# A change to a kernel

A Trainium2 kernel in Tile. Each change is traced through the code before it is run; then its result is given, and at the end why.

## The inputs

From the reference program:

~~~python
kernel_name = 'mk_conv_preact_d4_conv_nhwc96_7db3f0'
~~~

The reference program's inputs, by name, type and shape:

~~~text
x: float32 [8, 48, 48, 96]
L0_conv_in_proj_w: float32 [384, 96]
L0_conv_conv_w: float32 [192, 1, 3, 3]
L0_conv_conv_b: float32 [192]
L0_conv_x_proj_weight: float32 [4, 38, 192]
L0_conv_dt_projs_weight: float32 [4, 192, 6]
L0_conv_dt_projs_bias: float32 [4, 192]
L0_conv_A_logs: float32 [768, 16]
L0_conv_Ds: float32 [768]
L0_conv_out_norm_w: float32 [192]
L0_conv_out_norm_b: float32 [192]
L0_conv_out_proj_w: float32 [96, 192]
L1_conv_W1: float32 [384, 96]
L1_conv_b1: float32 [384]
L1_conv_W2: float32 [96, 384]
L1_conv_b2: float32 [96]
L1_conv_coef: float32 [384, 3]
L2_conv_in_w: float32 [4, 96, 384]
L2_conv_conv_w: float32 [4, 192, 4]
L2_conv_conv_b: float32 [4, 192]
L2_conv_xproj_w: float32 [4, 192, 38]
L2_conv_dt_w: float32 [4, 6, 192]
L2_conv_dt_b: float32 [4, 192]
L2_conv_A_log: float32 [4, 192, 16]
L2_conv_Dp: float32 [4, 192]
L2_conv_outp_w: float32 [4, 192, 96]
L2_conv_out_w: float32 [384, 96]
L2_conv_out_b: float32 [96]
L3_conv_in_proj_w: float32 [384, 96]
L3_conv_conv_w: float32 [192, 1, 3, 3]
L3_conv_conv_b: float32 [192]
L3_conv_x_proj_w: float32 [4, 38, 192]
L3_conv_dt_projs_w: float32 [4, 192, 6]
L3_conv_dt_projs_b: float32 [4, 192]
L3_conv_A_logs: float32 [768, 16]
L3_conv_Ds: float32 [768]
L3_conv_ln_g: float32 [192]
L3_conv_ln_b: float32 [192]
L3_conv_out_proj_w: float32 [96, 192]
~~~

## The kernel

This version passes the check below. Parts that the changes do not touch are left out, as marked.

~~~python
from contextlib import ExitStack
import numpy as np
import concourse.bass as bass
import concourse.tile as tile
from concourse import mybir
from concourse._compat import with_exitstack
F32 = mybir.dt.float32
AF = mybir.ActivationFunctionType
ALU = mybir.AluOpType
PSUM = bass.MemoryType.PSUM
DRAM = bass.MemoryType.DRAM
H, W, C = 48, 48, 96
L = H * W
DH = 96
NS = 16
NK = 4
R = 6
NBC = 2 * NS + R
P = 128
SEG = 48
BLKS = [(0, 10), (10, 10), (20, 10), (30, 10), (40, 8)]
BMAX = 480
NG = 8
UP = 96
# ... lines 25 to 27 left out
ON_POOL = (3,)
DIRS_SS = [(False, False), (True, False), (False, True), (True, True)]
DIRS_L2 = [(False, False), (False, True), (True, False), (True, True)]
def seq(t, col):
    if len(t.shape) == 2:
        return t.rearrange("p (h w) -> p w h" if col else "p (h w) -> p h w", w=W)
    return t.rearrange("p a (h w) -> p a w h" if col else "p a (h w) -> p a h w", w=W)
def rows(t, n):
    return t[:, :n].rearrange("p (r s) -> p r s", s=SEG)
class Block:
    def __init__(self, job, k, blk, first, last, rev):
        self.job, self.k, self.blk, self.first, self.last, self.rev = job, k, blk, first, last, rev
        self.r0, self.nr = BLKS[blk]
        self.n = self.nr * SEG
@with_exitstack
def vss_stack_kernel(ctx: ExitStack, tc: tile.TileContext, i: dict, out: bass.AP):
    nc = tc.nc
    nb = i["x"].shape[0]
    ctx.enter_context(tc.manual_schedule())
    const = ctx.enter_context(tc.tile_pool(name="const", bufs=1))
    dram = ctx.enter_context(tc.tile_pool(name="dram", bufs=1, space=DRAM))
    small = ctx.enter_context(tc.tile_pool(name="small", bufs=2))
    def images(name):
        return [dram.tile([C, L], F32, tag=f"{name}{b}", name=f"{name}{b}") for b in range(nb)]
    x1, x2, x3 = images("x1"), images("x2"), images("x3")
    def weights(pool, names):
        w = {}
        for name in names:
            shape = list(i[name].shape)
# ... lines 57 to 63 stand in the diff
    nc.gpsimd.memset(ones, 1.0 / (2 * DH))
    mean = const.tile([DH, DH], F32, tag="mean", name="mean")
    nc.gpsimd.memset(mean, 1.0 / (2 * DH))
    def negexp(a):
        nc.scalar.activation(a, a, AF.Exp)
        nc.scalar.mul(a, a, -1.0)
    def broadcast(pool, name):
        n = i[name].shape[1]
        t = pool.tile([DH, n], F32, tag=f"w_{name}", name=f"w_{name}")
        nc.sync.dma_start(t, i[name].to_broadcast([DH, n]))
        return t
    def group_norm(x, into, psum):
        st = small.tile([C, 6, nc.vector.BN_STATS_DIM], F32, tag="st", name="st")
        for n in range(6):
            nc.vector.bn_stats(st[:, n, :], x[:, 8 * n:8 * n + 8, :])
            if n % 2:
                yield
        mv = small.tile([C, 2], F32, tag="mv", name="mv")
        nc.vector.bn_aggr(mv, st)
        yield
        pm = psum()
        nc.tensor.matmul(pm[:C, :1], lhsT=wc["gmat"], rhs=mv[:, 0:1], start=True, stop=True)
        yield
        gm = small.tile([C, 1], F32, tag="gm", name="gm")
        nc.vector.tensor_copy(gm, pm[:C, :1])
        dev = small.tile([C, 1], F32, tag="dev", name="dev")
# ... lines 90 to 98 stand in the diff
        rs = small.tile([C, 1], F32, tag="rs", name="rs")
        nc.scalar.activation(rs, pv[:C, :1], AF.Sqrt, bias=eps5[:C])
        yield
        nc.vector.reciprocal(rs, rs)
        shift = small.tile([C, 1], F32, tag="shift", name="shift")
        nc.vector.scalar_tensor_tensor(shift, gm, -1.0, rs, ALU.mult, ALU.mult)
        yield
        for r0, nr in BLKS:
            nc.scalar.activation(into(r0, nr), x[:, r0:r0 + nr, :], AF.Identity, bias=shift, scale=rs)
            yield
    def scans(dirs, restart, a, pools, ps, stage1, diag, done, side):
# ... lines 110 to 130 stand in the diff
            o = pools["dbu"].tile([P, 3, BMAX], F32, tag="dbu", name="dbu")
# ... lines 132 to 146 stand in the diff
            da = ps("da", 3)
            das[t, g] = da
            nc.scalar.activation(da[:, :b.n], b.got[half][:, g, 0, :], AF.Exp, scale=a[:, b.k, ci:ci + 1])
        def scan(t, g):
            b, half, sg = groups[t]
            n = b.n
            ci = half * 12 + sg * 3 + g
            if g == 0:
                hs[t] = pools["h"].tile([P, 3, BMAX], F32, tag="h", name="h")
            init = 0.0 if b.first or restart else carry[:, ci:ci + 1]
            o, da, db = hs[t][:, g, :n], das.pop((t, g))[:, :n], dbus[t][:, g, :n]
            if b.rev:
                o, da, db = o[:, ::-1], da[:, ::-1], db[:, ::-1]
            nc.vector.tensor_tensor_scan(o, da, db, init, ALU.mult, ALU.add)
        def keep(t):
            b, half, sg = groups[t]
            if b.last or restart:
                return
            ci = half * 12 + sg * 3
            at = 0 if b.rev else b.n - 1
            nc.scalar.copy(carry[:, ci:ci + 3], hs[t][:, :, at])
        def make_hc(t):
# ... lines 169 to 180 stand in the diff
                nc.tensor.matmul(y[32 * g:32 * g + 32, :n], lhsT=wc["red"], rhs=hc[:, g, :n],
                                 start=(sg == 0), stop=(sg == 3 and diag is None))
            if sg == 3:
                if diag is not None:
                    nc.tensor.matmul(y[:DH, :n], lhsT=diag[:, b.k, half, :], rhs=b.ub[:, half, :n], start=False, stop=True)
                later.setdefault(at + 1, []).append(lambda: follow(b, half, at + 1))
# ... lines 187 to 253 stand in the diff
    def scan_pools(stack):
        def pool(name, bufs, **kw):
            return stack.enter_context(tc.tile_pool(name=name, bufs=bufs, **kw))
# ... lines 257 to 286 stand in the diff
        def pool(name, bufs, **kw):
            return stack.enter_context(tc.tile_pool(name=name, bufs=bufs, **kw))
        wt, big, zp, lnp, xio = pool("wt", 1), pool("big", 3), pool("z", 2), pool("ln", 2), pool("xio", 2)
        zdr = pool("zdr", 3, space=DRAM)
        w = weights(wt, [f"{l}_{n}" for n in ("in", "cb", "xp", "dtb", "a", "d", "nw", "nb", "out")])
        dtw = wt.tile([NBC, NK, 2, DH], F32, tag="dtw", name="dtw")
        nc.sync.dma_start(dtw[2 * NS:], i[f"{l}_dtw"])
        a = w[f"{l}_a"]
        negexp(a)
        dsum = wt.tile([DH, 2], F32, tag="dsum", name="dsum")
        nc.vector.tensor_reduce(dsum, w[f"{l}_d"], mybir.AxisListType.X, ALU.add)
        taps = broadcast(wt, f"{l}_cw").rearrange("p (t e) -> p t e", t=9)
        nc.vector.tensor_mul(taps, taps, w[f"{l}_in"][:, :2 * DH].unsqueeze(1).to_broadcast([DH, 9, 2 * DH]))
        wnb = wt.tile([DH, 2, C], F32, tag="wnb", name="wnb")
        for half in range(2):
            nc.scalar.activation(wnb[:, half, :], w[f"{l}_out"][:, half, :], AF.Identity, scale=w[f"{l}_nb"][:, half:half + 1])
        xpad = wt.tile([C, H + 2, W + 2], F32, tag="xpad", name="xpad")
        nc.gpsimd.memset(xpad, 0.0)
        us, yss, zs = {}, {}, {}
        def side_psum():
# ... lines 307 to 314 stand in the diff
            for r0, nr in BLKS:
                n = nr * SEG
                for half in range(2):
                    pu = side_psum()
                    for slot in range(7):
                        for tap in ((0, 1), (2, 3), (4,), (5,), (6,), (7,), (8,))[slot]:
                            dy, dx = tap // 3, tap % 3
                            nc.tensor.matmul(pu[:DH, :n], lhsT=taps[:, tap, half * DH:(half + 1) * DH],
# ... lines 323 to 329 stand in the diff
                    s = slice(r0 * W, r0 * W + n)
# ... lines 331 to 338 stand in the diff
            for r0, nr in BLKS:
                n = nr * SEG
                s = slice(r0 * W, r0 * W + n)
                pm = side_psum()
                for half in range(2):
                    nc.tensor.matmul(pm[:DH, :n], lhsT=mean, rhs=y[:, half, s], start=(half == 0), stop=(half == 1))
                yield
                yc = y[:, :, s]
                nc.vector.tensor_sub(yc, yc, pm[:DH, :n].unsqueeze(1).to_broadcast([DH, 2, n]))
                yield
                sq = lnp.tile([DH, 2, BMAX], F32, tag="sq", name="sq", bufs=1)
                nc.scalar.activation(sq[:, :, :n], yc, AF.Square)
                yield
                pv = side_psum()
                for c in range(n // CH):
                    for half in range(2):
                        nc.tensor.matmul(pv[:CH, c:c + 1], lhsT=sq[:, half, c * CH:(c + 1) * CH], rhs=ones,
                                         start=(half == 0), stop=(half == 1))
                yield
                nc.vector.tensor_copy(var[:, r0 * W // CH:(r0 * W + n) // CH], pv[:CH, :n // CH])
                yield
            nc.scalar.activation(var, var, AF.Sqrt, bias=eps5[:CH])
            yield
            nc.vector.reciprocal(var, var)
            yield
# ... lines 364 to 370 stand in the diff
                pr = side_psum()
                for c in range(n // CH):
                    at = r0 * W // CH + c
                    nc.tensor.matmul(pr[:DH, c * CH:(c + 1) * CH], lhsT=var[:, at:at + 1].to_broadcast([CH, DH]),
                                     rhs=wc["ident"], start=True, stop=True)
                yield
                for half in range(2):
                    nc.vector.scalar_tensor_tensor(y[:, half, s], y[:, half, s], w[f"{l}_nw"][:, half:half + 1], pr[:DH, :n],
                                                   ALU.mult, ALU.mult)
                yield
                nc.gpsimd.tensor_mul(y[:, :, s], y[:, :, s], z[:, :, :n])
                po = side_psum()
                for half in range(2):
                    nc.tensor.matmul(po[:C, :n], lhsT=wnb[:, half, :], rhs=z[:, half, :n], start=(half == 0), stop=False)
                yield
                for half in range(2):
                    nc.tensor.matmul(po[:C, :n], lhsT=w[f"{l}_out"][:, half, :], rhs=y[:, half, s],
                                     start=False, stop=(half == 1))
                yield
                nc.vector.tensor_add(xi[:, :n], xi[:, :n], po[:C, :n])
                nc.sync.dma_start(xout[b][:, s], xi[:, :n])
# ... lines 392 to 397 stand in the diff
                    yield
# ... lines 399 to 439 stand in the diff
                yss[b.job] = big.tile([DH, 2, L], F32, tag="big", name="ysum")
            ysum = yss[b.job][:, half]
            if b.k == 0:
                s = slice(b.r0 * W, b.r0 * W + n)
                nc.vector.scalar_tensor_tensor(ysum[:, s], us[b.job][:, half, s], dsum[:, half:half + 1], y[:DH, :n],
                                               ALU.mult, ALU.add)
            else:
                o = seq(ysum, dirs[b.k][0])[:, b.r0:b.r0 + b.nr, :]
# ... lines 448 to 453 stand in the diff
            pass
        scans(dirs, False, a, pools, ps, stage1, None, done, side)
        for _ in post(nb - 1):
            pass
        stack.close()
    def lines(xin, xout):
        stack = ExitStack()
# ... lines 461 to 481 stand in the diff
                    nc.tensor.matmul(p[:DH, :C], lhsT=wl["l2_outpt"][:, k, half, :], rhs=wl["l2_out"][:, k, :],
                                     start=True, stop=True)
                    nc.scalar.copy(wo[:, k, half, :], p[:DH, :C])
        pad = 3
        xpads = []
        for n in range(2):
            t = wt.tile([C, H + 2 * pad, W + 2 * pad], F32, tag=f"xpad{n}", name=f"xpad{n}")
# ... lines 489 to 501 stand in the diff
            if col:
                xp = xp.rearrange("p h w -> p w h")
# ... lines 504 to 552 stand in the diff
            n = b.n
            if half == 0:
                gated[b] = gp.tile([DH, 2, BMAX], F32, tag="gated", name="gated")
            nc.vector.tensor_mul(gated[b][:, half, :n], b.zb[:, half, :n], y[:DH, :n])
            if half == 0:
                return []
            got = {}
            def project():
                got["o"] = ps("s1", 2)
                t = gated.pop(b)
                for h in range(2):
                    nc.tensor.matmul(got["o"][:C, :n], lhsT=wo[:, b.k, h, :], rhs=t[:, h, :n], start=(h == 0), stop=(h == 1))
            def add():
                xv = seq(xs[b.job], dirs[b.k][0])[:, b.r0:b.r0 + b.nr, :]
                v = rows(got["o"][:C], n)
                if b.k == 0:
                    nc.vector.scalar_tensor_tensor(xv, v, w["l2_outb"], xv, ALU.add, ALU.add)
                else:
# ... lines 571 to 583 stand in the diff
        stack.close()
    def spectral(xin, xout):
        stack = ExitStack()
        def pool(name, bufs, **kw):
            return stack.enter_context(tc.tile_pool(name=name, bufs=bufs, **kw))
        wt, xpool, xnp, img, row, pp = (pool("wt", 1), pool("x", 2), pool("xn", 1), pool("img", 4), pool("row", 2),
                                        pool("ps", 1, space=PSUM))
        def ps(tag, bufs):
            return pp.tile([P, 512], F32, tag=tag, name=f"ps_{tag}", bufs=bufs)
        w = weights(wt, ("l1_w1", "l1_w1h", "l1_b1", "l1_w2", "l1_b2", "l1_coef", "upt", "downt"))
        coef, w2 = w["l1_coef"], w["l1_w2"]
        w2q = wt.tile([P, NM, C], F32, tag="w2q", name="w2q")
        w2l = wt.tile([P, NM, C], F32, tag="w2l", name="w2l")
        c01 = wt.tile([P, NM], F32, tag="c01", name="c01")
        nc.vector.tensor_mul(c01, coef[:, :, 1], w["l1_b1"])
        nc.vector.tensor_add(c01, c01, coef[:, :, 0])
        for m in range(NM):
            nc.vector.tensor_scalar(w2q[:, m, :], w2[:, m, :], coef[:, m, 2:3], None, ALU.mult)
            nc.vector.tensor_scalar(w2l[:, m, :], w2[:, m, :], coef[:, m, 1:2], None, ALU.mult)
        wlin = wt.tile([C, C], F32, tag="wlin", name="wlin")
        p = ps("a", 3)
        for m in range(NM):
            nc.tensor.matmul(p[:C, :C], lhsT=w["l1_w1h"][:, m, :], rhs=w2l[:, m, :], start=(m == 0), stop=(m == NM - 1))
        nc.scalar.copy(wlin, p[:C, :C])
        p = ps("a", 3)
        for m in range(NM):
            nc.tensor.matmul(p[:C, :1], lhsT=w2[:, m, :], rhs=c01[:, m:m + 1], start=(m == 0), stop=(m == NM - 1))
        bias = wt.tile([C, 1], F32, tag="bias", name="bias")
        nc.vector.tensor_add(bias, p[:C, :1], w["l1_b2"])
        def load(b):
            x = xpool.tile([C, L], F32, tag="x", name="x")
            nc.sync.dma_start(x, xin[b])
            return x
        nxt = load(0)
        for b in range(nb):
            x = nxt
            if b + 1 < nb:
                nxt = load(b + 1)
            xn = xnp.tile([C, L], F32, tag="xn", name="xn")
            for _ in group_norm(seq(x, False), lambda r0, nr: seq(xn, False)[:, r0:r0 + nr, :], lambda: ps("a", 3)):
                pass
            xr = seq(xn, False)
            xt = img.tile([H, W, C], F32, tag="img", name="xt")
            for w0 in range(0, W, 5):
                nw = min(5, W - w0)
                pt = ps("a", 3)
                for j in range(nw):
                    nc.tensor.transpose(pt[:H, j * C:(j + 1) * C], xr[:, :, w0 + j], wc["ident"])
                nc.scalar.copy(xt[:, w0:w0 + nw, :].rearrange("p a c -> p (a c)"), pt[:H, :nw * C])
            up = [img.tile([W, C, UP // 2], F32, tag="img", name=f"up{n}") for n in range(2)]
            for c0 in range(0, C, 5):
                ncs = min(5, C - c0)
                pu = ps("a", 3)
                for j in range(ncs):
                    nc.tensor.matmul(pu[:W, j * UP:(j + 1) * UP], lhsT=xt[:, :, c0 + j], rhs=w["upt"],
                                     start=True, stop=True)
                v = pu[:W, :ncs * UP].rearrange("p (c h) -> p c h", h=UP)
                nc.scalar.copy(up[0][:, c0:c0 + ncs, :], v[:, :, :UP // 2])
                nc.vector.tensor_copy(up[1][:, c0:c0 + ncs, :], v[:, :, UP // 2:])
# ... lines 643 to 645 left out
            def widen(n):
                h0, nh = rows5[n]
                px = ps("a", 3)
                for j in range(nh):
                    hh = h0 + j
                    nc.tensor.matmul(px[:C, j * UP:(j + 1) * UP], lhsT=up[hh // (UP // 2)][:, :, hh % (UP // 2)],
                                     rhs=w["upt"], start=True, stop=True)
                xus[n] = row.tile([C, 5 * UP], F32, tag="xu", name="xu")
                nc.vector.tensor_copy(xus[n][:, :nh * UP], px[:C, :nh * UP])
            def hidden(n):
                m5 = rows5[n][1] * UP
                hqs[n] = row.tile([P, NM, 5 * UP], F32, tag="hq", name="hq")
                for m in range(NM):
                    ph = ps("h", 3)
                    nc.tensor.matmul(ph[:, :m5], lhsT=w["l1_w1"][:, m * P:(m + 1) * P], rhs=xus[n][:, :m5],
                                     start=True, stop=True)
                    nc.scalar.activation(hqs[n][:, m, :m5], ph[:, :m5], AF.Square, bias=w["l1_b1"][:, m:m + 1])
            def narrow(n):
                h0, nh = rows5[n]
                xu, hq = xus.pop(n), hqs.pop(n)
                py = ps("y", 2)
# ... lines 667 to 675 left out
            last = len(rows5) - 1
            for n in range(-1, last + 2):
                if n + 1 <= last:
                    widen(n + 1)
                if 0 <= n <= last:
# ... lines 681 to 683 left out
            yh = img.tile([UP, C, W], F32, tag="img", name="yh")
            for c0 in range(0, C, 10):
                ncs = min(10, C - c0)
                pd = ps("a", 3)
                for j in range(ncs):
                    c = c0 + j
                    nc.tensor.matmul(pd[:UP, j * W:(j + 1) * W], lhsT=ym[c // (C // 2)][:, :, c % (C // 2)],
                                     rhs=w["downt"], start=True, stop=True)
                nc.scalar.copy(yh[:, c0:c0 + ncs, :].rearrange("p c w -> p (c w)"), pd[:UP, :ncs * W])
            for w0 in range(0, W, 10):
                nw = min(10, W - w0)
                po = ps("a", 3)
                for j in range(nw):
                    nc.tensor.matmul(po[:C, j * H:(j + 1) * H], lhsT=yh[:, :, w0 + j], rhs=w["downt"],
                                     start=True, stop=True)
                xv = seq(x, True)[:, w0:w0 + nw, :]
                nc.vector.scalar_tensor_tensor(xv, rows(po[:C], nw * H), bias, xv, ALU.add, ALU.add)
            nc.sync.dma_start(xout[b], x)
        stack.close()
    ss2d("l0", i["x"], x1)
    spectral(x1, x2)
    lines(x2, x3)
    ss2d("l3", x3, out)
def _halves(a):
    a = a.reshape(*a.shape[:-1], 2, DH)
# ... lines 709 to 717 stand in the diff
    f = np.arange(-lo, lo + 1)
    wave = np.cos(2 * np.pi * ((n[:, None] - n[None, :]) % UP)[..., None] * f / UP)
    up = 2.0 / UP * wave.sum(-1)[:, ::2]
    edge = np.where(np.abs(f) == lo, 0.5, 1.0)
    down = 1.0 / UP * (wave * edge).sum(-1)[::2, :]
    return np.float32(up.T), np.float32(down.T)
def _layouts(v):
    x = v["x"]
    d = {"x": x.transpose(0, 3, 1, 2).reshape(x.shape[0], C, L)}
    for l, p, names in (
        ("l0", "L0_conv_", ("x_proj_weight", "dt_projs_weight", "dt_projs_bias", "out_norm_w", "out_norm_b")),
        ("l3", "L3_conv_", ("x_proj_w", "dt_projs_w", "dt_projs_b", "ln_g", "ln_b")),
    ):
        xp, dtw, dtb, nw, nb = (v[p + n] for n in names)
        d[f"{l}_in"] = v[p + "in_proj_w"].T
        d[f"{l}_cw"] = v[p + "conv_w"].reshape(2 * DH, 9).T.reshape(1, -1)
        d[f"{l}_cb"] = _halves(v[p + "conv_b"])
        d[f"{l}_xp"] = _bc_first(xp.reshape(NK, NBC, 2, DH).transpose(3, 0, 2, 1))
        d[f"{l}_dtw"] = dtw.reshape(NK, 2, DH, R).transpose(3, 0, 1, 2)
        d[f"{l}_dtb"] = _halves(dtb)
        d[f"{l}_a"] = _per_chunk(v[p + "A_logs"])
        d[f"{l}_d"] = _halves(v[p + "Ds"].reshape(NK, 2 * DH)).transpose(0, 2, 1)
        d[f"{l}_nw"] = _halves(nw)
# ... lines 741 to 747 stand in the diff
    d["l2_dtw"] = v[p + "dt_w"].reshape(NK, R, 2, DH).transpose(1, 0, 2, 3)
    d["l2_dtb"] = _halves(v[p + "dt_b"])
    d["l2_a"] = _per_chunk(v[p + "A_log"])
    d["l2_d"] = _halves(v[p + "Dp"])
    d["l2_outpt"] = v[p + "outp_w"].reshape(NK, 2, DH, C).transpose(3, 0, 1, 2)
    d["l2_out"] = v[p + "out_w"].reshape(NK, C, C).transpose(1, 0, 2)
    d["l2_outb"] = v[p + "out_b"].reshape(C, 1)
    p = "L1_conv_"
    d["l1_w1"] = v[p + "W1"].T
    d["l1_w1h"] = v[p + "W1"].reshape(NM, P, C).transpose(1, 0, 2)
    d["l1_b1"] = v[p + "b1"].reshape(NM, P).T
    d["l1_w2"] = v[p + "W2"].T.reshape(NM, P, C).transpose(1, 0, 2)
    d["l1_b2"] = v[p + "b2"].reshape(C, 1)
    d["l1_coef"] = v[p + "coef"].reshape(NM, P, 3).transpose(1, 0, 2)
# ... lines 762 to 770 stand in the diff
    from concourse.bass_utils import run_bass_kernel_spmd
    arrays = {f"in_{k}_dram": a for k, a in _layouts({k: np.asarray(a) for k, a in inputs.items()}).items()}
    nc = bacc.Bacc("TRN2", target_bir_lowering=False, num_devices=1)
    ins = {k[3:-5]: nc.dram_tensor(k, a.shape, mybir.dt.from_np(a.dtype), kind="ExternalInput").ap()
           for k, a in arrays.items()}
    nb = arrays["in_x_dram"].shape[0]
    out = nc.dram_tensor("out_0_dram", (nb, C, L), F32, kind="ExternalOutput").ap()
    with tile.TileContext(nc) as tc:
        vss_stack_kernel(tc, ins, out)
    r = run_bass_kernel_spmd(nc, [arrays], core_ids=[0])
    y = r.results[0]["out_0_dram"]
    return np.ascontiguousarray(y.reshape(nb, C, H, W).transpose(0, 2, 3, 1))
~~~

## The check

Each version is built for the chip and then run in the instruction-level simulator with its race detector on. The run must end, and the outputs must be finite and agree with the reference within bounds. A version can fail by a data race, a semaphore race, a deadlock, NaN or inf, wrong values, a read of memory that it has not written, or a refusal by the build. The simulator fills memory that was never written with NaN and refuses most reads of bytes that still belong to an earlier tile. Tile gives a tile its slot at its first write; tiles of one tag take their slots in the order in which the code first writes them, while other ready work may be reordered; a deadlock over slots is found when the kernel is built. The race detector takes semaphore waits and drains, with what follows from them, as order. Queue order serves between TensorE's matmuls and transposes, except in the row-tile case below; on another engine it does not order a compute instruction's write after an earlier compute instruction's read, whatever the distance. It also counts as data races, when nothing orders them, two engines on one PSUM bank and 32-partition quadrant, reads included; two matmuls from different row tiles of one tiling mode into one bank and quadrant; and two Pool instructions in which different Q7 cores both read or both write the same 16 partitions, the cores being counted from each operand's start partition. A wait on an engine's compute instruction covers its earlier compute instructions. Most reads of SBUF or PSUM bytes last written under another tensor's name are refused, padding included.

## Change 1, to the kernel above

~~~diff
--- before.py
+++ after.py
@@ -57,7 +57,7 @@
             w[name] = pool.tile(shape, F32, tag=f"w_{name}", name=f"w_{name}")
             nc.sync.dma_start(w[name], i[name])
         return w
-    wc = weights(const, ("gmat", "ident", "red", "selb"))
+    wc = weights(const, ("gmat", "ident", "red"))
     eps5 = const.tile([P, 1], F32, tag="eps5", name="eps5")
     nc.gpsimd.memset(eps5, 1e-5)
     ones = const.tile([DH, 1], F32, tag="ones", name="ones")
@@ -90,9 +90,8 @@
         nc.vector.tensor_sub(dev, mv[:, 0:1], gm)
         nc.vector.tensor_mul(dev, dev, dev)
         nc.vector.tensor_add(dev, dev, mv[:, 1:2])
-        yield
-        yield
-        yield
+        for _ in range(7):
+            yield
         pv = psum()
         nc.tensor.matmul(pv[:C, :1], lhsT=wc["gmat"], rhs=dev, start=True, stop=True)
         yield
@@ -110,21 +109,26 @@
         blocks = [Block(job, k, blk, n == 0, n == len(BLKS) - 1, dirs[k][1])
                   for job in range(nb) for k in range(NK)
                   for n, blk in enumerate(range(len(BLKS))[::-1 if dirs[k][1] else 1])]
-        groups = [(b, half, sg) for b in blocks for half in range(2) for sg in range(4)]
+        groups = [(b, half, sg) for b in blocks for sg in range(4) for half in range(2)]
+        nt = len(groups)
         carry = pools["carry"].tile([P, 24], F32, tag="carry", name="carry")
-        dbus, das, hs, bps, bss, cs, ys = {}, {}, {}, {}, {}, {}, {}
+        dbus, das, hs, bps, bcs, ys = {}, {}, {}, {}, {}, {}
         later = {}
         def load_dd(b, half):
             t = pools["dd"].tile([P, 3 * 2 * BMAX], F32, tag="dd", name="dd")
-            for s in range(4):
-                nc.sync.dma_start(t[32 * s:32 * s + 32, :6 * b.n], b.dd[half])
+            nc.sync.dma_start(t[:, :6 * b.n], b.dd[half].unsqueeze(1).to_broadcast([32, 4, 6 * b.n]))
             b.got[half] = t[:, :6 * b.n].rearrange("p (g t n) -> p g t n", g=3, t=2)
-        def load_row(t, which, tag, bufs):
+        def load_bc(t):
             b, half, sg = groups[t]
-            r = pools["row"].tile([P, BMAX], F32, tag=tag, name=tag, bufs=bufs)
-            n0 = which * NS + 4 * sg
-            nc.sync.dma_start(r[:, :b.n], b.bcd[n0:n0 + 4, :b.n].unsqueeze(1).to_broadcast([4, 32, b.n]))
-            return r
+            r = pools["bc"].tile([P, 2 * BMAX], F32, tag="bc", name="bc")
+            rows4 = b.bcd[8 * sg:8 * sg + 8, :].rearrange("(s w) n -> s (w n)", w=2)
+            nc.sync.dma_start(r[:, :2 * b.n], rows4.unsqueeze(0).to_broadcast([32, 4, 2 * b.n]))
+            bcs[t] = bcs[t + 1] = r[:, :2 * b.n].rearrange("p (w n) -> p w n", w=2)
+        def copy_b(t):
+            b, half, sg = groups[t]
+            p = ps("b", 1)
+            nc.scalar.copy(p[:, :b.n], bcs[t][:, 0, :b.n])
+            bps[t] = bps[t + 1] = p
         def make_dbu(t):
             b, half, sg = groups[t]
             n = b.n
@@ -132,15 +136,9 @@
             dbus[t] = o
             du = b.got[half][:, :, 1, :]
             if sg in ON_POOL:
-                nc.gpsimd.tensor_mul(o[:, :, :n], du, bss.pop(t)[:, :n].unsqueeze(1).to_broadcast([P, 3, n]))
+                nc.gpsimd.tensor_mul(o[:, :, :n], du, bcs[t][:, 0, :n].unsqueeze(1).to_broadcast([P, 3, n]))
             else:
                 nc.vector.tensor_mul(o[:, :, :n], du, bps.pop(t)[:, :n].unsqueeze(1).to_broadcast([P, 3, n]))
-        def make_b(t):
-            b, half, sg = groups[t]
-            if sg in ON_POOL:
-                return
-            bps[t] = ps("b", 1)
-            nc.tensor.matmul(bps[t][:, :b.n], lhsT=wc["selb"][:, sg, :], rhs=b.bcl[:NS, :b.n], start=True, stop=True)
         def make_da(t, g):
             b, half, sg = groups[t]
             ci = half * 12 + sg * 3 + g
@@ -169,12 +167,12 @@
             b, half, sg = groups[t]
             n = b.n
             nc.gpsimd.tensor_mul(dbus[t][:, :, :n], hs.pop(t)[:, :, :n],
-                                 cs.pop(t)[:, :n].unsqueeze(1).to_broadcast([P, 3, n]))
+                                 bcs.pop(t)[:, 1, :n].unsqueeze(1).to_broadcast([P, 3, n]))
         def reduce(t, at):
             b, half, sg = groups[t]
             n = b.n
             if sg == 0:
-                ys[b, half] = ps("y", 1)
+                ys[b, half] = ps("y", 2)
             y = ys[b, half]
             hc = dbus.pop(t)
             for g in range(3):
@@ -187,67 +185,57 @@
         def follow(b, half, at):
             for n, step in done(b, half, ys.pop((b, half))):
                 later.setdefault(at + n, []).append(step)
-        def stage1_all(b):
+        def stage1_of(b):
             b.got = {}
-            for step in stage1(b):
+            sources(b, pools)
+            return stage1(b)
+        for b in blocks[:2]:
+            for step in stage1_of(b):
                 step()
-        for b in blocks[:2]:
-            stage1_all(b)
         for half in range(2):
             load_dd(blocks[0], half)
-        nt = len(groups)
-        for t in range(min(3, nt)):
-            cs[t] = load_row(t, 1, "c", 4)
-        make_b(0)
+        load_bc(0)
+        load_bc(2)
+        copy_b(0)
         make_dbu(0)
         for g in range(3):
             make_da(0, g)
-        make_b(1)
         steps, beside = [], None
         for t, (b, half, sg) in enumerate(groups):
-            slot = t % NG
+            slot, nblk = t % NG, t // NG
             if slot == 0:
-                nxt = blocks[t // NG + 2:t // NG + 3]
-                steps = []
-                if nxt:
-                    nxt[0].got = {}
-                    steps = stage1(nxt[0])
+                steps = stage1_of(blocks[nblk + 2]) if nblk + 2 < len(blocks) else []
                 if b.k == 0 and b.first:
                     beside = side(b.job)
-            if slot in (1, 5) and t // NG + 1 < len(blocks):
-                load_dd(blocks[t // NG + 1], slot // 4)
-            if t + 3 < nt:
-                cs[t + 3] = load_row(t + 3, 1, "c", 4)
-            for ahead in (t + 3,):
-                if ahead < nt and groups[ahead][2] in ON_POOL:
-                    bss[ahead] = load_row(ahead, 0, "bs", 2)
+            if slot in (2, 3) and nblk + 1 < len(blocks):
+                load_dd(blocks[nblk + 1], slot - 2)
+            if t % 2 and t + 3 < nt:
+                load_bc(t + 3)
             if t + 1 < nt and groups[t + 1][2] not in ON_POOL:
                 make_dbu(t + 1)
-            if t + 2 < nt:
-                make_b(t + 2)
-                if groups[t + 2][2] in ON_POOL:
-                    make_dbu(t + 2)
+            if t + 2 < nt and groups[t + 2][2] in ON_POOL:
+                make_dbu(t + 2)
             now = later.pop(t, [])
             for g in range(3):
                 scan(t, g)
                 if t + 1 < nt:
                     make_da(t + 1, g)
-                if g == 0:
+                if g == 0 and t % 2 == 0 and t + 2 < nt and groups[t + 2][2] not in ON_POOL:
+                    copy_b(t + 2)
+                if g == 1:
                     for step in now:
                         step()
             keep(t)
             make_hc(t)
-            if slot < len(steps):
-                steps[slot]()
-            next(beside, None)
             if t > 0:
                 reduce(t - 1, t)
-            if (slot == NG - 1) and b.k == NK - 1 and b.last:
+            next(beside, None)
+            for step in steps[slot:slot + 1] if slot < NG - 1 else steps[slot:]:
+                step()
+            if slot == NG - 1 and b.k == NK - 1 and b.last:
                 for _ in beside:
                     pass
         reduce(nt - 1, nt)
-        for t in sorted(later):
-            pass
         while later:
             for step in later.pop(min(later)):
                 step()
@@ -257,30 +245,22 @@
         ps = pool("ps", 1, space=PSUM)
         def psum(tag, bufs):
             return ps.tile([P, 512], F32, tag=tag, name=f"ps_{tag}", bufs=bufs)
-        pools = {"dd": pool("dd", 3), "row": pool("row", 1), "dbu": pool("dbu", 4), "h": pool("h", 3),
-                 "carry": pool("carry", 1), "dds": pool("dds", 1), "bcl": pool("bcl", 4),
+        pools = {"dd": pool("dd", 4), "bc": pool("bc", 3), "dbu": pool("dbu", 4), "h": pool("h", 3),
+                 "carry": pool("carry", 1), "dds": pool("dds", 1), "bcl": pool("bcl", 1),
                  "dr": pool("dr", 4, space=DRAM)}
         return pools, psum
     def sources(b, pools):
         b.dd = [pools["dr"].tile([32, 6 * b.n], F32, tag=f"dd{half}_{b.n}", name=f"dd{half}") for half in range(2)]
-        b.bcd = pools["dr"].tile([2 * NS, BMAX], F32, tag="bcd", name="bcd")
-        b.bcl = pools["bcl"].tile([NBC, BMAX], F32, tag="bcl", name="bcl")
-        b.dds = {}
+        b.bcd = pools["dr"].tile([2 * NS, b.n], F32, tag=f"bcd_{b.n}", name="bcd")
     def store_dd(b, half):
-        nc.sync.dma_start(b.dd[half].rearrange("j (g m) -> g j m", g=3), b.dds[half][:, :2 * b.n])
-    def delta_and_du(b, half, pools, pd, bias, u, far):
-        n = b.n
-        t = pools["dds"].tile([DH, 2 * BMAX], F32, tag=f"dds{half}", name="dds")
-        b.dds[half] = t
-        nc.scalar.activation(t[:, :n], pd[:DH, :n], AF.Softplus, bias=bias)
+        nc.sync.dma_start(b.dd[half].rearrange("j (g m) -> g j m", g=3), b.dds[:, half, :2 * b.n])
     def make_du(b, half, u, far):
         n = b.n
-        t = b.dds[half]
+        t = b.dds[:, half]
         nc.gpsimd.tensor_mul(rows(t[:, n:2 * n], n), rows(t, n), u)
         if far:
             at = SEG - 1 if b.rev else 0
             nc.gpsimd.memset(rows(t, n)[:, :, at:at + 1], FAR)
-        store_dd(b, half)
     def ss2d(l, xin, xout, b0=0):
         stack = ExitStack()
         pools, ps = scan_pools(stack)
@@ -307,8 +287,9 @@
             return ps("side", 1)
         def front(b):
             x = xpad[:, 1:1 + H, 1:1 + W]
-            nc.sync.dma_start(x, seq(xin[b], False))
             yield from group_norm(x, lambda r0, nr: xpad[:, 1 + r0:1 + r0 + nr, 1:1 + W], side_psum)
+        def load_x(b):
+            nc.sync.dma_start(xpad[:, 1:1 + H, 1:1 + W], seq(xin[b], False))
         def conv(b):
             us[b] = big.tile([DH, 2, L], F32, tag="big", name="u")
             zs[b] = zdr.tile([DH, 2, L], F32, tag="z", name="zd")
@@ -323,7 +304,7 @@
                                              rhs=xpad[:, r0 + dy:r0 + dy + nr, dx:dx + W],
                                              start=(tap == 0), stop=(tap == 8))
                         if slot == 6:
-                            pz = ps("s1", 2)
+                            pz = ps("s1", 1)
                             nc.tensor.matmul(pz[:DH, :n], lhsT=w[f"{l}_in"][:, (2 + half) * DH:(3 + half) * DH],
                                              rhs=xpad[:, 1 + r0:1 + r0 + nr, 1:1 + W], start=True, stop=True)
                         yield
@@ -331,8 +312,8 @@
                     nc.scalar.activation(us[b][:, half, s], pu[:DH, :n], AF.Silu, bias=w[f"{l}_cb"][:, half:half + 1])
                     z = zp.tile([DH, BMAX], F32, tag="z", name="z")
                     nc.scalar.activation(z[:, :n], pz[:DH, :n], AF.Silu)
+                    yield
                     nc.sync.dma_start(zs[b][:, half, s], z[:, :n])
-                    yield
         def post(b):
             y = yss[b]
             var = small.tile([CH, L // CH], F32, tag="var", name="var")
@@ -364,7 +345,7 @@
             for r0, nr in BLKS:
                 n = nr * SEG
                 s = slice(r0 * W, r0 * W + n)
-                z = lnp.tile([DH, 2, BMAX], F32, tag="zin", name="zin")
+                z = lnp.tile([DH, 2, BMAX], F32, tag="zin", name="zin", bufs=1)
                 nc.sync.dma_start(z[:, :, :n], zs[b][:, :, s])
                 xi = xio.tile([C, BMAX], F32, tag="xi", name="xi")
                 nc.sync.dma_start(xi[:, :n], xin[b][:, s])
@@ -392,6 +373,9 @@
                 yield
         def side(job):
             used = 0
+            more = job + 1 < nb
+            if more:
+                load_x(job + 1)
             if job > 0:
                 for _ in range(3):
                     used += 1
@@ -399,41 +383,51 @@
                 for _ in post(job - 1):
                     used += 1
                     yield
-            if job + 1 < nb:
+            if more:
                 for _ in front(job + 1):
                     used += 1
                     yield
-                while used < 10 * NG - 10:
-                    used += 1
-                    yield
-                while used % NG:
+                while used < 10 * NG:
                     used += 1
                     yield
                 yield from conv(job + 1)
         def stage1(b):
-            sources(b, pools)
             n = b.n
             u = seq(us[b.job], dirs[b.k][0])[:, :, b.r0:b.r0 + b.nr, :]
             got = {}
-            def bc():
-                got["p"] = ps("s1", 2)
+            def raw(half):
+                got["p"] = ps("s1", 1)
+                nc.tensor.matmul(got["p"][:DH, :n], lhsT=dtw[2 * NS:, b.k, half, :], rhs=b.bcl[2 * NS:, :n],
+                                 start=True, stop=True)
+            def biased(half):
+                nc.scalar.activation(b.dds[:, half, :n], got["p"][:DH, :n], AF.Identity,
+                                     bias=w[f"{l}_dtb"][:, b.k, half:half + 1])
+            def s0():
+                got["p"] = ps("s1", 1)
                 for half in range(2):
                     nc.tensor.matmul(got["p"][:NBC, :n], lhsT=w[f"{l}_xp"][:, b.k, half, :], rhs=u[:, half],
                                      start=(half == 0), stop=(half == 1))
-            def copy():
+            def s1():
+                b.bcl = pools["bcl"].tile([NBC, BMAX], F32, tag="bcl", name="bcl")
                 nc.scalar.copy(b.bcl[:, :n], got["p"][:NBC, :n])
-                nc.sync.dma_start(b.bcd[:, :n], b.bcl[:2 * NS, :n])
-            def raw():
-                for half in range(2):
-                    got[half] = ps("s1", 2)
-                    nc.tensor.matmul(got[half][:DH, :n], lhsT=dtw[2 * NS:, b.k, half, :], rhs=b.bcl[2 * NS:, :n],
-                                     start=True, stop=True)
-            def soft():
-                for half in range(2):
-                    delta_and_du(b, half, pools, got[half], w[f"{l}_dtb"][:, b.k, half:half + 1], None, False)
-            def du(half):
-                return lambda: make_du(b, half, u[:, half], False)
-            return [bc, copy, raw, soft, du(0), du(1)]
+            def s2():
+                nc.sync.dma_start(b.bcd, b.bcl[:2 * NS, :n])
+                raw(0)
+            def s3():
+                b.dds = pools["dds"].tile([DH, 2, 2 * BMAX], F32, tag="dds", name="dds")
+                biased(0)
+                raw(1)
+            def s4():
+                biased(1)
+                nc.scalar.activation(b.dds[:, :, :n], b.dds[:, :, :n], AF.Softplus)
+            def s5():
+                make_du(b, 0, u[:, 0], False)
+            def s6():
+                make_du(b, 1, u[:, 1], False)
+                store_dd(b, 0)
+            def s7():
+                store_dd(b, 1)
+            return [s0, s1, s2, s3, s4, s5, s6, s7]
         def done(b, half, y):
             n = b.n
             if b.job not in yss:
@@ -448,6 +442,7 @@
                 nc.vector.tensor_add(o, o, rows(y[:DH], n))
             return []
         dirs = DIRS_SS
+        load_x(0)
         for _ in front(0):
             pass
         for _ in conv(0):
@@ -461,21 +456,19 @@
         pools, ps = scan_pools(stack)
         def pool(name, bufs, **kw):
             return stack.enter_context(tc.tile_pool(name=name, bufs=bufs, **kw))
-        wt, xpool, up, gp = pool("wt", 1), pool("x", 2), pool("u", 3), pool("gated", 2)
-        w = weights(wt, [f"l2_{n}" for n in ("in", "cb", "xp", "dtb", "a", "d", "outb")])
+        wt, xpool, up, gp = pool("wt", 1), pool("x", 2), pool("u", 3), pool("gated", 1)
+        w = weights(wt, [f"l2_{n}" for n in ("inz", "cb", "xp", "dtb", "a", "d", "outb")])
         dtw = wt.tile([NBC, NK, 2, DH], F32, tag="dtw", name="dtw")
         nc.sync.dma_start(dtw[2 * NS:], i["l2_dtw"])
         a = w["l2_a"]
         negexp(a)
         taps = broadcast(wt, "l2_cw").rearrange("p (k t e) -> p k t e", k=NK, t=4)
-        for k in range(NK):
-            nc.vector.tensor_mul(taps[:, k], taps[:, k],
-                                 w["l2_in"][:, k, :2 * DH].unsqueeze(1).to_broadcast([DH, 4, 2 * DH]))
         diag = wt.tile([DH, NK, 2, DH], F32, tag="diag", name="diag")
         wo = wt.tile([DH, NK, 2, C], F32, tag="wo", name="wo")
         with tc.tile_pool(name="wtmp", bufs=1) as wtmp:
-            wl = weights(wtmp, ("l2_outpt", "l2_out"))
+            wl = weights(wtmp, ("l2_outpt", "l2_out", "l2_inu"))
             for k in range(NK):
+                nc.vector.tensor_mul(taps[:, k], taps[:, k], wl["l2_inu"][:, k].unsqueeze(1).to_broadcast([DH, 4, 2 * DH]))
                 for half in range(2):
                     nc.scalar.activation(diag[:, k, half, :], wc["ident"], AF.Identity, scale=w["l2_d"][:, k, half:half + 1])
                     p = ps("s1", 2)
@@ -489,13 +482,13 @@
             nc.gpsimd.memset(t, 0.0)
             xpads.append(t)
         xs = {}
-        def front(b):
+        def load_x(b):
             xs[b] = xpool.tile([C, L], F32, tag="x", name="x")
             nc.sync.dma_start(xs[b], xin[b])
+        def front(b):
             xp = xpads[b % 2]
-            yield from group_norm(seq(xs[b], False), lambda r0, nr: xp[:, pad + r0:pad + r0 + nr, pad:pad + W], lambda: ps("side", 1))
+            yield from group_norm(seq(xs[b], False), lambda r0, nr: xp[:, pad + r0:pad + r0 + nr, pad:pad + W], lambda: ps("s1", 2))
         def stage1(b):
-            sources(b, pools)
             n = b.n
             col, rev = dirs[b.k]
             xp = xpads[b.job % 2]
@@ -504,49 +497,50 @@
             got = {}
             def shifted(off):
                 return xp[:, pad + b.r0:pad + b.r0 + b.nr, pad + off:pad + off + SEG]
-            def conv(half):
-                got["u", half] = ps("s1", 2)
-                for tap in range(4):
-                    off = tap - 3 if not rev else 3 - tap
-                    nc.tensor.matmul(got["u", half][:DH, :n], lhsT=taps[:, b.k, tap, half * DH:(half + 1) * DH],
-                                     rhs=shifted(off), start=(tap == 0), stop=(tap == 3))
-            def gate(half):
-                got["z", half] = ps("side", 1)
-                nc.tensor.matmul(got["z", half][:DH, :n], lhsT=w["l2_in"][:, b.k, (2 + half) * DH:(3 + half) * DH],
-                                 rhs=shifted(0), start=True, stop=True)
             def s0():
-                conv(0)
+                for half in range(2):
+                    got["u", half] = ps("s1", 2)
+                    for tap in range(4):
+                        off = tap - 3 if not rev else 3 - tap
+                        nc.tensor.matmul(got["u", half][:DH, :n], lhsT=taps[:, b.k, tap, half * DH:(half + 1) * DH],
+                                         rhs=shifted(off), start=(tap == 0), stop=(tap == 3))
             def s1():
-                conv(1)
-                gate(0)
-            def s2():
                 b.ub = up.tile([DH, 2, BMAX], F32, tag="ub", name="ub")
-                b.zb = up.tile([DH, 2, BMAX], F32, tag="zb", name="zb")
                 for half in range(2):
                     nc.scalar.activation(b.ub[:, half, :n], got["u", half][:DH, :n], AF.Silu,
                                          bias=w["l2_cb"][:, b.k, half:half + 1])
-                nc.scalar.activation(b.zb[:, 0, :n], got["z", 0][:DH, :n], AF.Silu)
-            def s3():
+            def s2():
                 got["p"] = ps("s1", 2)
                 for half in range(2):
                     nc.tensor.matmul(got["p"][:NBC, :n], lhsT=w["l2_xp"][:, b.k, half, :], rhs=b.ub[:, half, :n],
                                      start=(half == 0), stop=(half == 1))
+            def s3():
+                b.bcl = pools["bcl"].tile([NBC, BMAX], F32, tag="bcl", name="bcl")
+                nc.scalar.copy(b.bcl[:, :n], got["p"][:NBC, :n])
             def s4():
-                nc.scalar.copy(b.bcl[:, :n], got["p"][:NBC, :n])
-                nc.sync.dma_start(b.bcd[:, :n], b.bcl[:2 * NS, :n])
-            def s5():
+                nc.sync.dma_start(b.bcd, b.bcl[:2 * NS, :n])
                 for half in range(2):
                     got[half] = ps("s1", 2)
                     nc.tensor.matmul(got[half][:DH, :n], lhsT=dtw[2 * NS:, b.k, half, :], rhs=b.bcl[2 * NS:, :n],
                                      start=True, stop=True)
-                gate(1)
+            def s5():
+                b.dds = pools["dds"].tile([DH, 2, 2 * BMAX], F32, tag="dds", name="dds")
+                for half in range(2):
+                    nc.scalar.activation(b.dds[:, half, :n], got[half][:DH, :n], AF.Softplus,
+                                         bias=w["l2_dtb"][:, b.k, half:half + 1])
+                for half in range(2):
+                    got["z", half] = ps("s1", 2)
+                    nc.tensor.matmul(got["z", half][:DH, :n], lhsT=w["l2_inz"][:, b.k, half * DH:(half + 1) * DH],
+                                     rhs=shifted(0), start=True, stop=True)
             def s6():
-                nc.scalar.activation(b.zb[:, 1, :n], got["z", 1][:DH, :n], AF.Silu)
-                for half in range(2):
-                    delta_and_du(b, half, pools, got[half], w["l2_dtb"][:, b.k, half:half + 1], None, True)
+                b.zb = up.tile([DH, 2, BMAX], F32, tag="zb", name="zb")
+                for half in range(2):
+                    nc.scalar.activation(b.zb[:, half, :n], got["z", half][:DH, :n], AF.Silu)
+                make_du(b, 0, rows(b.ub[:, 0], n), True)
             def s7():
-                for half in range(2):
-                    make_du(b, half, rows(b.ub[:, half], n), True)
+                make_du(b, 1, rows(b.ub[:, 1], n), True)
+                store_dd(b, 0)
+                store_dd(b, 1)
             return [s0, s1, s2, s3, s4, s5, s6, s7]
         gated = {}
         def done(b, half, y):
@@ -571,13 +565,17 @@
                     nc.vector.tensor_add(xv, xv, v)
                 if b.k == NK - 1 and b.last:
                     nc.sync.dma_start(xout[b.job], xs[b.job])
-            return [(2, project), (3, add)]
+            return [(1, project), (2, add)]
         def side(job):
             if job + 1 < nb:
-                for _ in range(4 * NG + 7):
+                for _ in range(NG):
+                    yield
+                load_x(job + 1)
+                for _ in range(3 * NG + 3):
                     yield
                 yield from front(job + 1)
         dirs = DIRS_L2
+        load_x(0)
         for _ in front(0):
             pass
         scans(dirs, True, a, pools, ps, stage1, diag, done, side)
@@ -709,9 +707,10 @@
     return np.moveaxis(a, -1, 0)
 def _per_chunk(a):
     a = a.reshape(NK, 2, 3, 32, 4, 4)
-    return a.transpose(5, 3, 0, 1, 4, 2).reshape(P, NK, 24)
+    return a.transpose(3, 5, 0, 1, 4, 2).reshape(P, NK, 24)
 def _bc_first(a):
-    return np.concatenate([a[..., R:], a[..., :R]], axis=-1)
+    bc = a[..., R:].reshape(*a.shape[:-1], 2, NS)
+    return np.concatenate([np.moveaxis(bc, -2, -1).reshape(*a.shape[:-1], 2 * NS), a[..., :R]], axis=-1)
 def _filters():
     n = np.arange(UP, dtype=np.float64)
     lo = UP // 4
@@ -741,7 +740,7 @@
         d[f"{l}_nb"] = _halves(nb)
         d[f"{l}_out"] = v[p + "out_proj_w"].reshape(C, 2, DH).transpose(2, 1, 0)
     p = "L2_conv_"
-    d["l2_in"] = v[p + "in_w"].transpose(1, 0, 2)
+    d["l2_inu"], d["l2_inz"] = np.split(v[p + "in_w"].transpose(1, 0, 2), 2, axis=-1)
     d["l2_cw"] = v[p + "conv_w"].transpose(0, 2, 1).reshape(1, -1)
     d["l2_cb"] = _halves(v[p + "conv_b"])
     d["l2_xp"] = _bc_first(v[p + "xproj_w"].reshape(NK, 2, DH, NBC).transpose(2, 0, 1, 3))
@@ -762,9 +761,7 @@
     d["upt"], d["downt"] = _filters()
     d["ident"] = np.eye(C, dtype=np.float32)
     d["gmat"] = np.kron(np.eye(32), np.full((3, 3), 1 / 3)).astype(np.float32)
-    d["red"] = np.tile(np.eye(32, dtype=np.float32), (4, 1))
-    n, sg, s = np.arange(NS), np.arange(4), np.repeat(np.arange(4), 32)
-    d["selb"] = (n[:, None, None] == 4 * sg[None, :, None] + s[None, None, :]).astype(np.float32)
+    d["red"] = np.repeat(np.eye(32, dtype=np.float32), 4, axis=0)
     return {k: np.ascontiguousarray(a) for k, a in d.items()}
 def kernel(**inputs):
     import concourse.bacc as bacc
~~~

### Trace

1. Hunks in order.
- `selb` leaves const.
- `group_norm`: three yields become seven.
- `scans`: group order becomes sg-major with half inner. `load_dd` is one DMA, and `load_bc` fetches B and C together into tag `bc`. `copy_b` fills PSUM tag `b` from ScalarE. `make_dbu` and `make_hc` read `bcs`. `y` gets 2 banks, and the loop is rescheduled.
- `scan_pools`: dd 4, bc 3, bcl 1, `dds` one [96,2,960] tile, `bcd_{n}` sized by n.
- `ss2d`: `load_x` is split out, `s1` drops to 1 bank, the z store moves behind a yield, `zin` has 1 buffer, side pads to 80, stage1 has eight steps.
- `lines`: `l2_in` is split, gated 1, `front` uses `s1`, new steps, `project`/`add` at +1/+2.
- Host: `_per_chunk`, `_bc_first`, `red`.

2. Does the layout stay consistent? `b.dd[half].unsqueeze(1).to_broadcast([32, 4, 6 * b.n])` puts channel j, state s on partition 4j+s. `unsqueeze(0).to_broadcast([32, 4, 2 * b.n])` gives 4j+s as well. `transpose(3, 5, 0, 1, 4, 2)` orders j, s, k, half, sg, g, so p=4j+s and ci=half*12+sg*3+g. `np.repeat(eye(32), 4, axis=0)` sums rows 4j..4j+3 into column j. All four agree.

3. Are the right B and C rows fetched? `_bc_first` interleaves, so row 2n+w has w=0 for B and w=1 for C, with dt at rows 32..37. For sg=2, s=1, rows 16..23 are taken and the pair 18,19 is n=9=4*2+1. `"(s w) n -> s (w n)"` needs a row pitch of n, and `bcd` is now [32, b.n], written whole in one DMA, so the 384-column block holds too. The destination is a plain 128-partition slice, so it steps partitions in dim 0 only, as the Trainium skill's DMA page asks; the zero step is on the source, which may repeat.

4. PSUM banks. In `ss2d`: da 3, b 1, y 2, s1 1, side 1 = 8. In `lines`: da 3, b 1, y 2, s1 2 = 8, with every former `side` use moved to `s1`. The total is exactly the eight banks of the PSUM page.

5. Can the single `b` bank be overwritten or deadlock? At t=0, `make_dbu(1)` is issued before `copy_b(2)`; t=1 issues `make_dbu(2)`; t=2 issues `make_dbu(3)`, then `copy_b(4)`. At slot 4, `make_dbu(5)` precedes and slot 6 is ON_POOL, so nothing is copied. Slot 6 copies for the next block's slot 0. Every earlier reader is already traced. Pool reads only the SBUF tile `bcs`, and the VectorE multiply has one PSUM input.

6. `bc` with 3 slots: at t=1 `load_bc(4)` joins tiles 0 and 2, and tile 0 retires with `make_hc(1)`, giving three live. At t=3 tile 0 is gone and 2, 4, 6 live. The final load is at t=nt-3 for nt... t+3 must be below nt; with nt even and t odd, that last trip is t=nt-5, loading pair nt-2. Each pair is loaded before its `copy_b` or Pool multiply.

7. `dbu` with 4: at slot 4 tiles 3, 4, 5, 6 live; `reduce(3)` ends that trip. At slot 5 the set is 4..7. `dd` with 4: two for the current block, two for the next loaded at slots 2 and 3; the previous block's last read came at the preceding slot 7 or earlier. `store_dd` for a block ran at slots 6 and 7 of an earlier block, before the load.

8. `y` with 2: half 0 ends in `reduce` at slot 7 and is read by `follow` at slot 0; half 1 ends at slot 0 and is read at slot 1 inside the g loop. New `y` tiles are first written by `reduce` at the end of slot 1 and at slot 2. Both old ones are read by then, and the two accumulations sit in different banks.

9. Does one `s1` bank in `ss2d` collide with `pz`? The steps hold it s0→s1, s2→s3, s3→s4. `pz` is written at conv slot 6 and read at slot 7. This fits if conv starts on slot 0. Front yields 3+1+1+7+1+1+1+5=20. Post yields 25+2+25=52, plus 3 first, total 75, padded to 80. Conv's 10×8 yields fill calls 80..159; the last z store comes out in the drain at slot 7. Since `next(beside)` precedes the step, call 86 writes `pz`, s6 allocates no `s1`, call 87 reads it, and slot 0 is free again.

10. `s1` with 2 in `lines`: s0 takes two, s1 reads both. Slot 2: `project` takes one and s2 one. Slot 3: `add` and s3 read them. s4 takes two; s5 reads them and then takes two; s6 reads those. Front starts at call 35, so `pm` is at call 39 (slot 7) and read at call 40 before s0. Seven yields put `pv` at call 47, again slot 7, read at 48 before s0. The seven yields are exactly this alignment.

11. Other single buffers. `bcl`: s1 writes, `raw(1)` in s3 is the last read. `dds`: s3 writes, s7 stores. Gated: written at slots 0 and 1, read by `project` at slot 2. `zin`: its last matmul reader precedes the next DMA in trace order. `ub` and `zb`, 3 each: blocks n, n+1, n+2 after slot 1. `x`, 2: `load_x` at call 8 follows the last `add` and store at slot 3.

12. `xpad` is reloaded at call 0 of side; conv of that image was drained before, so Tile orders the write behind its matmuls. Next-job steps start at block 18, when `us[job+1]` exists and its rows 0..19 are written.

13. Space in `ss2d`: dd +11520, bcl −5760, bc equal to the old 11520, dds equal: +5760. Against it, zin −3840 and selb −2048, net −128 bytes. `lines`: +5760−3840 (gated)−2048, also −128; `l2_inu` moves 3072 bytes from wt to wtmp, leaving the peak no higher.

14. Values: Identity with bias, then Softplus in place over `[:, :, :n]`, equals the old Softplus with bias; `du` is formed afterwards. `np.split` gives 192 columns each, matching `[:2*DH]` and the gate half. The removed helpers have no caller in the printed lines.

15. Forecast: no fault was found. The riskiest access is the `s1` sharing between `pz` or front's `pm`/`pv` and the stage steps; `while used < 10 * NG` and `for _ in range(7)` close it. What remains is the builder's handling of the new leading-zero-step source.

Verdict before the run: it passes the check (chance of passing: 84 in 100).

### Result

The version passed the check. It also gave the right result on a Trainium2 chip.

## Why change 1 passed

A near version produced NaN or inf:

~~~text
NonfiniteError: bcd_811 has 24576 nan elements, 20%
~~~

From that version to this one:

~~~diff
--- before.py
+++ after.py
@@ -121,8 +121,8 @@
         def load_bc(t):
             b, half, sg = groups[t]
-            r = pools["bc"].tile([P, 2, BMAX], F32, tag="bc", name="bc")
+            r = pools["bc"].tile([P, 2 * BMAX], F32, tag="bc", name="bc")
             rows4 = b.bcd[8 * sg:8 * sg + 8, :].rearrange("(s w) n -> s (w n)", w=2)
-            nc.sync.dma_start(r.rearrange("p w n -> p (w n)"), rows4.unsqueeze(0).to_broadcast([32, 4, 2 * BMAX]))
-            bcs[t] = bcs[t + 1] = r
+            nc.sync.dma_start(r[:, :2 * b.n], rows4.unsqueeze(0).to_broadcast([32, 4, 2 * b.n]))
+            bcs[t] = bcs[t + 1] = r[:, :2 * b.n].rearrange("p (w n) -> p w n", w=2)
         def copy_b(t):
             b, half, sg = groups[t]
@@ -252,5 +252,5 @@
     def sources(b, pools):
         b.dd = [pools["dr"].tile([32, 6 * b.n], F32, tag=f"dd{half}_{b.n}", name=f"dd{half}") for half in range(2)]
-        b.bcd = pools["dr"].tile([2 * NS, BMAX], F32, tag="bcd", name="bcd")
+        b.bcd = pools["dr"].tile([2 * NS, b.n], F32, tag=f"bcd_{b.n}", name="bcd")
     def store_dd(b, half):
         nc.sync.dma_start(b.dd[half].rearrange("j (g m) -> g j m", g=3), b.dds[:, half, :2 * b.n])
@@ -412,5 +412,5 @@
                 nc.scalar.copy(b.bcl[:, :n], got["p"][:NBC, :n])
             def s2():
-                nc.sync.dma_start(b.bcd[:, :n], b.bcl[:2 * NS, :n])
+                nc.sync.dma_start(b.bcd, b.bcl[:2 * NS, :n])
                 raw(0)
             def s3():
@@ -519,5 +519,5 @@
                 nc.scalar.copy(b.bcl[:, :n], got["p"][:NBC, :n])
             def s4():
-                nc.sync.dma_start(b.bcd[:, :n], b.bcl[:2 * NS, :n])
+                nc.sync.dma_start(b.bcd, b.bcl[:2 * NS, :n])
                 for half in range(2):
                     got[half] = ps("s1", 2)
~~~

The change could most easily have broken where B and C are fetched as one row pair. `rearrange("(s w) n -> s (w n)", w=2)` merges two whole DRAM rows, so the DMA reads every column, whereas the old `load_row` read only `:b.n`. The passing version sizes the tensor by the block, `tile([2 * NS, b.n], ...)` under tag `bcd_{b.n}`. `s2` and `s4` fill it whole with `dma_start(b.bcd, b.bcl[:2 * NS, :n])`, and the load moves `2 * b.n` elements per partition.

The near version kept `bcd` at `BMAX` columns, wrote `b.bcd[:, :n]` and read `2 * BMAX`. For the block `(40, 8)`, n is 384, so 96 of 480 columns per row were never written. The broadcast read names 32 × 4 × 960 = 122880 elements, of which 20% is 24576. Both figures match the message, which names `bcd`. The deciding rule is the check's: memory never written is NaN. The consumers slice `:b.n`, so those columns would likely not have entered the result; a chip run of the near version is not run.

The trace in hindsight. The forecast was right. Step 3 decided it: it ties the row pitch to `b.n`, sees `bcd` "written whole in one DMA" and tests the 384-column block, though it does not name unwritten padding as the danger. Steps 9 and 10 close the bank sharing; their call counts recount correctly.

Step 12 is true but understated in "rows 0..19 are written": conv starts at call 80, block 18 starts at call 144, and 64 calls at 16 per row block give rows 0..39.

Step 7 says `store_dd` "ran at slots 6 and 7"; in `lines` both stores are in `s7`, slot 7. Step 11 gives the steps for `bcl` and `dds` of `ss2d` only; in `lines`, `s3` writes `bcl`, `s4` reads it last, and `s5` writes `dds`.

Step 6 first says "The final load is at t=nt-3", then rightly gives nt-5.

The result settles step 15's doubt about the zero-step source.

To carry over. When a change merges row slices of a scratch DRAM tensor into one longer contiguous read, check for the shortest block that the writer fills every column the merged read names, not just those the consumers use.
